# A change to a kernel

A Trainium2 kernel in raw Bass. Each change is traced through the code before it is run; then its result is given, and at the end why.

## The inputs

From the reference program:

~~~python
kernel_name = 'mk_xattn_seq_d4_seqx_r4_0947b1'
~~~

The reference program's inputs, by name, type and shape:

~~~text
x: float32 [4, 512, 256]
ctx_1024: float32 [4, 512, 256]
mask_BxSxS_ik0: int32 [4, 512, 512]
mask_BxSxS2_if1: int32 [4, 512, 512]
mask_BxSxS2_ik0: int32 [4, 512, 512]
L0_xattn_Wq1: float32 [16, 256, 16]
L0_xattn_Wk1: float32 [16, 256, 16]
L0_xattn_Wv1: float32 [16, 256, 16]
L0_xattn_Wq2: float32 [16, 256, 16]
L0_xattn_Wk2: float32 [16, 256, 16]
L0_xattn_Wv2: float32 [16, 256, 16]
L0_xattn_ln1_g: float32 [256]
L0_xattn_ln1_b: float32 [256]
L0_xattn_ln2_g: float32 [256]
L0_xattn_ln2_b: float32 [256]
L0_xattn_ln3_g: float32 [256]
L0_xattn_ln3_b: float32 [256]
L0_xattn_fc1_w: float32 [256, 256]
L0_xattn_fc1_b: float32 [256]
L0_xattn_fc2_w: float32 [256, 256]
L0_xattn_fc2_b: float32 [256]
L1_xattn_norm1_w: float32 [256]
L1_xattn_norm2_w: float32 [256]
L1_xattn_norm3_w: float32 [256]
L1_xattn_sa_wq: float32 [256, 256]
L1_xattn_sa_wk: float32 [256, 256]
L1_xattn_sa_wv: float32 [256, 256]
L1_xattn_sa_wo: float32 [256, 256]
L1_xattn_ca_wq: float32 [256, 256]
L1_xattn_ca_wk: float32 [256, 256]
L1_xattn_ca_wv: float32 [256, 256]
L1_xattn_ca_wo: float32 [256, 256]
L1_xattn_gate_w: float32 [8, 256]
L1_xattn_exp_w1: float32 [8, 1024, 256]
L1_xattn_exp_w2: float32 [8, 256, 1024]
L1_xattn_sh_w1: float32 [1024, 256]
L1_xattn_sh_w2: float32 [256, 1024]
L2_xattn_sa_wq: float32 [256, 256]
L2_xattn_sa_bq: float32 [256]
L2_xattn_sa_wk: float32 [256, 256]
L2_xattn_sa_bk: float32 [256]
L2_xattn_sa_wv: float32 [256, 256]
L2_xattn_sa_bv: float32 [256]
L2_xattn_sa_wo: float32 [256, 256]
L2_xattn_sa_bo: float32 [256]
L2_xattn_ca_wq: float32 [256, 256]
L2_xattn_ca_bq: float32 [256]
L2_xattn_ca_wk: float32 [256, 256]
L2_xattn_ca_bk: float32 [256]
L2_xattn_ca_wv: float32 [256, 256]
L2_xattn_ca_bv: float32 [256]
L2_xattn_ca_wo: float32 [256, 256]
L2_xattn_ca_bo: float32 [256]
L2_xattn_ff_w1: float32 [256, 1024]
L2_xattn_ff_b1: float32 [1024]
L2_xattn_ff_w2: float32 [1024, 256]
L2_xattn_ff_b2: float32 [256]
L2_xattn_ln1_g: float32 [256]
L2_xattn_ln1_b: float32 [256]
L2_xattn_ln2_g: float32 [256]
L2_xattn_ln2_b: float32 [256]
L2_xattn_ln3_g: float32 [256]
L2_xattn_ln3_b: float32 [256]
L3_xattn_Wq: float32 [256, 256]
L3_xattn_bq: float32 [256]
L3_xattn_Wk: float32 [256, 256]
L3_xattn_bk: float32 [256]
L3_xattn_Wv: float32 [256, 256]
L3_xattn_bv: float32 [256]
L3_xattn_gamma: float32 [256]
L3_xattn_beta: float32 [256]
~~~

## The kernel

This version passes the check below. Parts that the changes do not touch are left out, as marked.

~~~python
from contextlib import ExitStack
import concourse.bass as bass
from concourse import mybir
F32 = mybir.dt.float32
F32R = mybir.dt.float32r
BF16 = mybir.dt.bfloat16
I32 = mybir.dt.int32
U32 = mybir.dt.uint32
ALU = mybir.AluOpType
ACT = mybir.ActivationFunctionType
AX = mybir.AxisListType
B, S, D = 4, 512, 256
P = 128
KB = D // P
QT = S // P
NT = B * QT
E, HID = 8, 4 * D
HB = HID // P
SLOTS = 512
G = SLOTS // P
GS = 2 * G
BIG = float(2 ** 66)
WQ, WK, WV, WO, WEND = 0, 256, 512, 768, 1024
SELW = 512 + 64
class Stage:
    def __init__(self, name, dk=16, causal=False, mask=None, length=False, kv="self", rms=False,
                 wo=False, bias=False, ln=True, eps=1e-5):
        self.name, self.dk, self.causal, self.mask, self.length = name, dk, causal, mask, length
        self.kv, self.rms, self.wo, self.bias, self.ln, self.eps = kv, rms, wo, bias, ln, eps
        self.heads = D // dk
        self.slot = 2 * dk
        self.stack = 4 * dk
        self.per_stack = P // self.stack
        self.per_group = P // self.slot
        self.unit = self.per_group
        self.half = G * self.unit
        self.pairs = 2 * self.half
        self.later = 3 if wo else 1
        self.after = (8 if wo else 6) + self.later
        jobs = [("x", 0, "A"), ("x", 1, "D")]
        if kv == "mctx":
            jobs += [("c", 0, "A"), ("c", 1, "D")]
        half = [[(kind, g, "AD"[g % 2]) for g in range(n * G, (n + 1) * G)] for kind in "QK" for n in range(KB)]
        jobs += [("q", 0, "D"), ("q", 1, "D"), *half[0], ("k", 0, "D"), *half[1], ("k", 1, "D"), *half[2], *half[3]]
        self.jobs = jobs
        self.values = "DDDD" if bias else "ADAD"
    def width(self, qt):
        return (qt + 1) * P if self.causal else S
    def pair(self, i):
        u, r = i // self.unit, i % self.unit
        return u // G * 2 + 2 * r // self.unit, u % G * self.per_group + 2 * r % self.unit
    def place(self, i, e):
        qt, h0 = self.pair(i)
        return i // self.unit % 2, (h0 + e) % self.per_group, qt % 2
    def finishing(self, step, lag):
        for qt in range(QT):
            if step == (qt // 2 + 1) * self.half - 1 + lag + qt % 2 * self.later:
                return qt
def freed(jobs, n):
    return (sum(e == "A" for _, _, e in jobs[:n]), sum(e == "D" for _, _, e in jobs[:n]))
ATT = [
    Stage("L0 self", causal=True, length=True),
    Stage("L0 cross", length=True, kv="mctx"),
    Stage("L1 self", mask=0, rms=True, wo=True, ln=False),
    Stage("L1 cross", mask=1, kv="ctx", rms=True, wo=True, ln=False),
    Stage("L2 self", mask=2, wo=True, bias=True),
    Stage("L2 cross", mask=1, kv="ctx", wo=True, bias=True),
    Stage("L3", dk=32, causal=True, kv="ctx", bias=True, eps=1e-6),
]
class Feed:
    def __init__(self, hb, experts=1, masked=False):
        self.hb, self.experts, self.masked = hb, experts, masked
        self.norm = experts == 1
        self.width = hb * P * 2 * KB
        self.chunks = self.width // S
        self.blocks = QT * hb
        self.ahead = 2
FEED = {"f0": Feed(D // P, masked=True), "moe": Feed(HB, E + 1), "f2": Feed(HB)}
ORDER = ["a0", "a1", "f0", "a2", "a3", "moe", "a4", "a5", "f2", "a6"]
BLOCKS = [["a0", "a1"], ["f0"], ["a2", "a3"], ["moe"], ["a4", "a5"], ["f2"], ["a6"]]
PER_TURN = 2
TURNS = E // PER_TURN
PARTS = ((0, 0), (1, 0), (0, 1))
FEW = 2
class Signal:
    def __init__(self, sem, per, unit=1, after=None):
        self.sem, self.per, self.unit, self.base = sem, per, unit, {}
        total = self.start = 1 if unit == 1 else 0
        for st in ORDER:
            self.base[st] = total
            total += (per.get(st, 0) * B + (after or {}).get(st, 0)) * unit
        self.total = total
    def at(self, st, b, k):
        b, off = b if isinstance(b, tuple) else (b, 0)
        per = self.per.get(st, 0) * self.unit
        return b * per + (self.base[st] + off * per + k * self.unit)
def times(b, n, more=0):
    b, off = b if isinstance(b, tuple) else (b, 0)
    return b * n + (off * n + more)
def transition(prev, new):
    steps, jobs, out, total = [], [], [], 0
    if prev:
        a = ATT[int(prev[0][1:])]
        steps = [("step", *prev, k) for k in range(a.pairs, a.pairs + a.after)]
        total = len(steps)
    if new:
# ... lines 107 to 114 left out
def attention_items(eng, stages, st):
    n, a = stages.index(st), ATT[int(st[1:])]
    def steps(b, following):
        for k in range(a.pairs):
            if k == a.pairs // 4 and following:
                yield ("tokens", *following, 0)
            if k == a.pairs // 2 and following:
                yield ("norms", *following, 0)
            yield ("step", st, b, k)
            for t in (2 * k, 2 * k + 1) if k < 2 else ():
                yield ("value", st, b, t)
    if n == 0:
        yield ("tokens", st, 0, 0)
        yield ("norms", st, 0, 0)
    yield from transition((stages[n - 1], B - 1) if n else None, (st, 0))
# ... lines 130 to 138 left out
def build(nc, io, ctx):
    def sb(name, shape, dt):
        return ctx.enter_context(nc.sbuf_tensor(name, shape, dt))
    def sem(name):
        return ctx.enter_context(nc.semaphore(name))
    def signal(name, unit=1, after=None, **per):
        out = {}
        for key, n in per.items():
            for st in ORDER:
                if st == key or (key == "att" and st[0] == "a") or (key == "feed" and st[0] == "f"):
                    out[st] = n(st) if callable(n) else n
        return Signal(sem(name), out, unit, after)
    att = {f"a{n}": s for n, s in enumerate(ATT)}
    X = sb("X", [P, NT, D], F32)
# ... lines 153 to 162 left out
    identb = sb("identb", [P, P], BF16)
    causal = sb("causal", [P, P], BF16)
    gw = sb("gw", [P, KB, E], F32)
    norm3 = sb("norm3", [P, KB], F32)
# ... lines 167 to 179 left out
    SB = [ctx.enter_context(nc.psum_tensor(f"scores{n}", [P, 2, S], F32)) for n in range(2)]
    TB = [ctx.enter_context(nc.psum_tensor(f"turned{n}", [P, S], F32)) for n in range(2)]
    OB = ctx.enter_context(nc.psum_tensor("outputs", [P, S], F32))
    MB = ctx.enter_context(nc.psum_tensor("mixed", [P, S], F32))
    RING = [SB[n // 2][:, n % 2, :] for n in range(4)]
    OUTS = [TB[0], TB[1], OB, MB]
    def nA(st):
        return freed(att[st].jobs, 99)[0]
    def nD(st):
        return freed(att[st].jobs, 99)[1]
    def njob(st):
        return len(att[st].jobs)
    def npair(st):
        return att[st].pairs
    def with_wo(st):
        return QT if att[st].wo else 0
    def with_ln(st):
        return QT if att[st].ln else 0
    c_first = sem("c_first")
    c_const = sem("c_const")
# ... lines 200 to 210 left out
    c_maskb = signal("c_maskb", a2=1, a3=1, a4=1, a5=1)
    c_xs = signal("c_xs", att=1, after={"moe": QT})
    c_cs = signal("c_cs", a1=1)
    c_ss = signal("c_ss", a2=1, a3=1, after={"moe": QT})
# ... lines 215 to 219 left out
    c_VA = signal("c_VA", att=lambda st: att[st].values.count("A"))
    c_VD = signal("c_VD", att=lambda st: att[st].values.count("D"))
# ... lines 222 to 231 left out
    c_tD = signal("c_tD", att=npair)
    c_tA = signal("c_tA", att=npair)
    c_pv = signal("c_pv", att=2 * G)
    c_oT = signal("c_oT", att=2 * G)
# ... lines 236 to 244 left out
    c_xout = signal("c_xout", att=QT, feed=QT)
    def count(f):
        return {"moe": {"moe": f(FEED["moe"]) * PER_TURN},
                "rest": {"f0": f(FEED["f0"]), "f2": f(FEED["f2"]), "moe": f(FEED["moe"])}}
    def counted(name, f):
        n = count(f)
        return Signal(sem(name), n["moe"], 1, n["rest"])
# ... lines 252 to 269 left out
    def tile(b, qt):
        return X[:, bass.ds(times(b, QT, qt), 1), :].rearrange("p o d -> p (o d)")
    def wait_x(eng, st, b):
        before = ORDER[ORDER.index(st) - 1]
        if st == "a0":
            eng.wait_ge(*((c_x0, 16) if type(b) is int and b == 0 else (c_x, 16)))
        elif before == "moe":
            eng.wait_ge(c_hD.sem, c_hD.at(st, 0, 0))
        else:
            eng.wait_ge(c_xout.sem, c_xout.at(before, b, QT))
    def wait_weights(eng, n):
        eng.wait_ge(c_w[n % 2], 48 * (n // 2 + 1))
    def deviation(pool, st, b, qt, eps):
        r = qt % 2
        pool.wait_ge(c_var.sem, c_var.at(st, b, qt + 1))
        pool.tensor_tensor(ve[:, r, :], mv[:, r, 1:2], eps_of[eps], ALU.add)
        pool.drain()
        pool.tensor_tensor(rstd[:, r, :], ve[:, r, :], minus_half[:, 0:1], ALU.pow).then_inc(c_rstd.sem, 1)
    def gain(pool, st, b, qt, gamma, beta):
        pool.wait_ge(c_xh.sem, c_xh.at(st, b, qt + 1))
        pool.tensor_tensor(xh[:, qt % 2, :], xh[:, qt % 2, :], gamma, ALU.mult)
        pool.drain()
        pool.tensor_tensor(tile(b, qt), xh[:, qt % 2, :], beta, ALU.add).then_inc(c_xout.sem, 1)
    def moments(dve, st, b, qt):
        r = qt % 2
        dve.drain()
        dve.bn_stats(bn[:, r, :], y[:, r, :])
        dve.drain()
        dve.bn_aggr(mv[:, r, :], bn[:, r, :]).then_inc(c_var.sem, 1)
    def centre(dve, st, b, qt):
        r = qt % 2
        dve.wait_ge(c_rstd.sem, c_rstd.at(st, b, qt + 1))
        dve.wait_ge(c_xout.sem, c_xout.at(st, b, max(qt - 1, 0)))
        dve.tensor_scalar(xh[:, r, :], y[:, r, :], mv[:, r, 0:1], rstd[:, r, :], ALU.subtract,
                          ALU.mult).then_inc(c_xh.sem, 1)
    def load_expert(sp, st, e):
        f = FEED[st]
        if f.experts == 1:
            sp.dma_start(wcolf[:, 0:f.hb], io[f"{st}col"]).then_inc(c_rawb, 16)
            sp.dma_start(wrowf[:, :, :], io[f"{st}row"]).then_inc(c_rawb, 16)
        src = io[f"{st}w"] if f.experts == 1 else io[f"{st}w"][bass.ds(e, 1), :, :].rearrange("o p n -> (o p) n")
        sp.dma_start(raw[:, 0:f.width], src).then_inc(c_raw, 16)
    def attention_block(mem, stages):
        def sb(name, shape, dt):
            return mem.enter_context(nc.sbuf_tensor(f"{name}_{stages[0]}", shape, dt))
# ... lines 315 to 320 left out
        Q = sb("Q", [P, GS, S], F32R)
        K = sb("K", [P, GS, S], F32R)
        parts = sb("parts", [P, KB, 2, S], F32R)
        V = sb("V", [P, QT, SLOTS], F32)
        prob = sb("prob", [P, 3, 2, S], F32)
        probT = sb("probT", [P, 2, 4, QT, 2 * P], F32)
        selectf = probT[:, 0, :, :, :].rearrange("p s k n -> p (s k n)")[:, 0:2 * SELW].rearrange("p (a n) -> p a n", a=2)
        oT = sb("oT", [P, G, 2 * P], F32)
        o = sb("o", [P, D], F32)
# ... lines 330 to 343 left out
        def value_bank(t):
            return (OB, MB)[t % 2][:, 0:D]
        first, last = stages[0] == ORDER[0], stages[-1] == ORDER[-1]
        ones_at = {st: sum(s[0][0] == "a" for s in BLOCKS[:BLOCKS.index(stages) + 1]) for st in stages}
        @block.sync
        def _(sp):
            def weights(n):
                if n >= 2:
                    after = f"a{n - 1}"
                    sp.wait_ge(c_xout.sem, c_xout.at(after, 0, 0))
                    sp.wait_ge(c_pv.sem, c_pv.at(after, 0, 0))
                k = n % 2
                sp.dma_start(wt[:, k, :, :], io[f"w{n}"]).then_inc(c_w[k], 16)
                sp.dma_start(wcol[:, k, :], io[f"col{n}"]).then_inc(c_w[k], 16)
                sp.dma_start(wrow[:, k, :, :], io[f"row{n}"]).then_inc(c_w[k], 16)
# ... lines 359 to 372 left out
            if first:
                tokens = io["x"].rearrange("b (q p) d -> p (b q) d", p=P)
                sp.dma_start(X[:, 0:QT, :], tokens[:, 0:QT, :]).then_inc(c_x0, 16)
                for dst, name in ((identf, "identf"), (selectf, "select16")):
                    sp.dma_start(dst[(slice(None),) * len(dst.shape)], io[name]).then_inc(c_first, 16)
                weights(0)
                sp.dma_start(X[:, QT:NT, :], tokens[:, QT:NT, :]).then_inc(c_x, 16)
                for dst, name in ((identb, "identb"), (causal, "causal"), (selq, "selq"), (iota, "iota"), (gw, "gw"),
                                  (iota8, "iota8"), (norm3, "norm3")):
                    sp.dma_start(dst[(slice(None),) * len(dst.shape)], io[name]).then_inc(c_const, 16)
                weights(1)
            if stages == ["a6"]:
# ... lines 385 to 402 left out
        def _(pool):
            def stage_tokens(st, b):
                wait_x(pool, st, b)
                pool.wait_ge(c_job.sem, c_job.at(st, b, 0))
                tiles = X[:, bass.ds(times(b, QT), QT), :]
                if not att[st].rms:
                    pool.tensor_copy(xs, tiles).then_inc(c_xs.sem, 1)
                    return
                pool.tensor_tensor(xs, tiles, tiles, ALU.mult).then_inc(c_sq.sem, 1)
            def norms(st, b):
                tiles = X[:, bass.ds(times(b, QT), QT), :]
                pool.wait_ge(c_ss.sem, c_ss.at(st, b, 1))
                pool.tensor_tensor(rs4[:, :], ms[:, :], minus_half[:, :], ALU.pow)
                pool.drain()
                pool.tensor_tensor(xs, tiles, rs4[:, :].unsqueeze(2).to_broadcast([P, QT, D]), ALU.mult)\
                    .then_inc(c_xs.sem, 1)
            def weights(n):
                a, k = ATT[n], n % 2
                wait_weights(pool, n)
                wq = wt[:, k, :, WQ:WK]
                pool.tensor_scalar(wq, wq, -a.dk ** -0.5, None, ALU.mult)
                pool.tensor_scalar(wcol[:, k, 0:KB], wcol[:, k, 0:KB], -a.dk ** -0.5, None, ALU.mult)
                pool.drain()
                pool.sem_inc(c_ready, 1)
            def attention(item, st, b, n):
                a = att[st]
                k = int(st[1:]) % 2
                if item == "tokens":
                    stage_tokens(st, b)
                    if st == "a0" and type(b) is int:
                        weights(0)
                    if a.kv == "mctx":
                        pool.wait_ge(c_keep.sem, c_keep.at(st, b, 1))
                        pool.wait_ge(c_kv.sem, c_kv.at(st, b, 1))
                        pool.wait_ge(c_job.sem, c_job.at(st, b, 0))
                        pool.tensor_tensor(cs, cn, keep[:, 1, bass.ds(times(b, QT), QT)].unsqueeze(2)
                                           .to_broadcast([P, QT, D]), ALU.mult).then_inc(c_cs.sem, 1)
                if item == "norms" and a.rms:
                    norms(st, b)
                if item == "settled" and int(st[1:]) + 1 < len(ATT):
                    weights(int(st[1:]) + 1)
                if item == "mask" and a.mask is not None:
                    pool.wait_ge(c_mask.sem, c_mask.at(st, b, 1))
                    pool.wait_ge(c_max.sem, c_max.at(st, b, 0))
                    pool.sem_inc(c_masking, 1)
                    pool.tensor_scalar(maskb[:, :, :], maski[:, :, :], 0.0, BIG, ALU.is_equal, ALU.mult)\
                        .then_inc(c_maskb.sem, 1)
                if item == "step" and a.ln:
                    qt = a.finishing(n, 8 if a.wo else 6)
                    if qt is not None:
                        deviation(pool, st, b, qt, a.eps)
                        gain(pool, st, b, qt, wrow[:, k, 2, :], wrow[:, k, 3, :])
            if first:
                for s in (c_maskb, c_sq, c_xs, c_cs, c_rstd, c_xout):
                    pool.sem_inc(s.sem, s.start)
                for eps, column in eps_of.items():
                    pool.memset(column, eps)
                pool.memset(minus_half[:, :], -0.5)
                pool.drain()
            for st in stages:
                for entry in attention_items(pool, stages, st):
                    attention(*entry)
        @block.tensor
        def _(pe):
            def turn_tokens(out, src, kb):
                for qt in range(QT):
                    last = pe.transpose(out[:, qt * P:(qt + 1) * P], src[:, qt, kb * P:(kb + 1) * P],
                                        identf[:, :])
                return last
            def bank_free(st, b, jobs, j):
                if j >= 4:
                    fa, fd = freed(jobs, j - 3)
                    if jobs[j - 4][2] == "A":
                        pe.wait_ge(c_A.sem, c_A.at(st, b, fa))
                    else:
                        pe.wait_ge(c_D.sem, c_D.at(st, b, fd))
            def all_free(st, b, jobs, n):
                fa, fd = freed(jobs, n)
                pe.wait_ge(c_A.sem, c_A.at(st, b, fa))
                pe.wait_ge(c_D.sem, c_D.at(st, b, fd))
            def scores(st, a, b, i):
                qt, h0 = a.pair(i)
                w = a.width(qt)
                if i == 0:
                    all_free(st, b, a.jobs, len(a.jobs))
                    if a.length:
                        pe.wait_ge(c_pen.sem, c_pen.at(st, b, 1))
                for e in range(2):
                    s, g = (h0 + e) % a.per_stack, (h0 + e) // a.per_stack
                    rows = slice(s * a.stack, (s + 1) * a.stack)
                    out = SB[i % 2][:, e, 0:w]
                    if i >= 2:
                        pe.wait_ge(c_exp.sem, c_exp.at(st, b, 2 * i - 3 + e))
                    last = pe.matmul(out, Q[rows, g, qt * P:(qt + 1) * P], K[rows, g, 0:w],
                                     start=True, stop=not (a.causal or a.length))
                    if a.length:
                        last = pe.matmul(out, selh[:, h0 + e, :], pen[:, 0:w], start=False, stop=not a.causal)
                    if a.causal:
                        last = pe.matmul(out[:, w - P:w], identb[:, :], causal[:, :], start=False, stop=True)
                    last.then_inc(c_scores.sem, 1)
            def turns(st, a, b, i):
                qt, _ = a.pair(i)
                for e in range(2):
                    pe.wait_ge(c_exp.sem, c_exp.at(st, b, 2 * i + 1 + e))
                    free = c_tA if e else c_tD
                    pe.wait_ge(free.sem, free.at(st, b, i))
                    for kb in range(a.width(qt) // P):
                        last = pe.transpose(TB[e][:, kb * P:(kb + 1) * P],
                                            prob[:, i % 3, e, kb * P:(kb + 1) * P], identf[:, :])
                    last.then_inc(c_turn.sem, 1)
            def values(st, a, b, i):
                u = i // a.unit
                half, g = u // G, u % G
                pe.wait_ge(c_tD.sem, c_tD.at(st, b, i + 1))
                pe.wait_ge(c_tA.sem, c_tA.at(st, b, i + 1))
                if u == 0:
                    pe.wait_ge(c_VA.sem, c_VA.at(st, b, a.values.count("A")))
                    pe.wait_ge(c_VD.sem, c_VD.at(st, b, a.values.count("D")))
                pe.wait_ge(c_oT.sem, c_oT.at(st, b, u))
                for lo, hi in ((0, 1), (1, 2)) if a.causal else ((0, 2),):
                    blocks = a.width(2 * half + hi - 1) // P
                    for kb in range(blocks):
                        for s in range(a.per_group):
                            rows = slice(s * a.slot, (s + 1) * a.slot)
                            h = g * a.per_group + s
                            last = pe.matmul(OB[rows, lo * P:hi * P], V[:, kb, h * a.slot:(h + 1) * a.slot],
                                             probT[:, u % 2, s, kb, lo * P:hi * P], start=(kb == 0),
                                             stop=(kb == blocks - 1))
                last.then_inc(c_pv.sem, 1)
            def attention(item, st, b, n):
                a = att[st]
                k = int(st[1:]) % 2
                if item == "job":
                    kind, idx, _ = a.jobs[n]
                    bank = RING[n % 4]
                    if n == 0:
                        if type(b) is int and b == 0:
                            wait_weights(pe, int(st[1:]))
                            pe.wait_ge(c_ready, int(st[1:]) + 1)
                            pe.wait_ge(c_select, 1 + (st == "a6"))
                        all_free(st, b, a.jobs, 0)
                    if n in (0, 2) and not (st == "a0" and type(b) is int):
                        pe.wait_ge(c_exp.sem, c_exp.at(st, b, 0 if n else -2))
                    bank_free(st, b, a.jobs, n)
# ... lines 547 to 567 left out
                    elif kind in "QK":
                        block, c0 = idx // G, idx % G * P
                        shift = a.dk if kind == "Q" else 2 * a.dk
                        if c0 == 0:
                            all_free(st, b, a.jobs, a.jobs.index((kind.lower(), block, "D")) + 1)
                        for part in range(2):
                            c = c0 + 64 - part * shift
                            last = pe.matmul(bank, select[:, "QK".index(kind), c:c + P], parts[:, block, part, :],
                                             start=(part == 0), stop=(part == 1))
                    last.then_inc(c_job.sem, 1)
                if item == "value":
                    if n == 0:
                        pe.wait_ge(c_oT.sem, c_oT.at(st, b, 0))
                    if n == 1:
                        pe.wait_ge(c_o.sem, c_o.at(st, b, 0))
                        pe.wait_ge(c_yD.sem, c_yD.at(st, b, 0))
                    if n >= 2:
                        free = c_VA if a.values[n - 2] == "A" else c_VD
                        pe.wait_ge(free.sem, free.at(st, b, a.values[:n - 1].count(a.values[n - 2])))
                    src = xT if a.kv == "self" else kvT
                    for kb in range(KB):
# ... lines 589 to 591 left out
                if item == "length":
                    if st == "a0" and type(b) is int:
                        pe.wait_ge(c_const, 112)
                        pe.wait_ge(c_selh, 1)
                    all_free(st, b, a.jobs, len(a.jobs))
                    pe.wait_ge(c_qz.sem, c_qz.at(st, b, 1))
                    pe.wait_ge(c_o.sem, c_o.at(st, b, 0))
                    for g in range(GS):
                        last = pe.matmul(MB[0:32, :], qz[:, g, :], K[:, g, :], start=(g == 0), stop=(g == GS - 1))
                    last.then_inc(c_e0.sem, 1)
                if item == "step":
                    if n < a.pairs:
                        scores(st, a, b, n)
                    if 2 <= n < a.pairs + 2:
                        turns(st, a, b, n - 2)
                    i = n - 3
                    if 0 <= i < a.pairs and (i + 1) % a.unit == 0:
                        values(st, a, b, i)
                    qt = a.finishing(n, 5)
                    if qt is not None:
                        pe.wait_ge(c_oT.sem, c_oT.at(st, b, (qt // 2 + 1) * G))
                        pe.wait_ge(c_o.sem, c_o.at(st, b, qt))
                        if a.wo:
                            pe.wait_ge(c_yD.sem, c_yD.at(st, b, qt))
                        for g in range(G):
                            last = pe.transpose(MB[:, g * P:(g + 1) * P], oT[:, g, qt % 2 * P:(qt % 2 + 1) * P],
                                                identf[:, :])
                        last.then_inc(c_on.sem, 1)
                    qt = a.finishing(n, 6) if a.wo else None
                    if qt is not None:
                        pe.wait_ge(c_o.sem, c_o.at(st, b, qt + 1))
                        for kb in range(KB):
                            last = pe.transpose(MB[:, kb * P:(kb + 1) * P], o[:, kb * P:(kb + 1) * P],
                                                identf[:, :])
                        last.then_inc(c_ot.sem, 1)
                    qt = a.finishing(n, 7) if a.wo else None
                    if qt is not None:
                        pe.wait_ge(c_otn.sem, c_otn.at(st, b, qt + 1))
                        for kb in range(KB):
                            last = pe.matmul(MB[:, 0:D], oTn[:, kb, :], wt[:, k, kb, WO:WEND],
                                             start=(kb == 0), stop=(kb == KB - 1))
                        last.then_inc(c_y.sem, 1)
            if first:
                for s in (c_job, c_V, c_e0, c_scores, c_turn, c_pv, c_on, c_ot, c_y, c_turned, c_hid, c_h):
                    pe.sem_inc(s.sem, s.start)
                pe.wait_ge(c_first, 32)
            for st in stages:
                for entry in attention_items(pe, stages, st):
                    attention(*entry)
        @block.scalar
        def _(act):
            def attention(item, st, b, n):
                a = att[st]
                k = int(st[1:]) % 2
                if item == "job":
# ... lines 647 to 662 left out
                        if a.rms:
                            act.activation(xT[:, idx, :], bank, ACT.Identity, bias=0.0,
                                           scale=wcol[:, k, 4 + idx:5 + idx]).then_inc(c_A.sem, 1)
                        else:
                            act.activation(xT[:, idx, :], bank, ACT.Copy).then_inc(c_A.sem, 1)
                    elif kind == "c":
                        act.activation(kvT[:, idx, :], bank, ACT.Copy).then_inc(c_A.sem, 1)
                if item == "value" and a.values[n] == "A":
                    if n == 0:
                        act.wait_ge(c_ones, ones_at[st])
                    act.wait_ge(c_V.sem, c_V.at(st, b, n + 1))
                    act.activation(V[:, n, :].rearrange("p (h s) -> p h s", s=a.slot)[:, :, 0:a.dk],
                                   value_bank(n).rearrange("p (h s) -> p h s", s=a.dk), ACT.Copy)\
                        .then_inc(c_VA.sem, 1)
                if item == "step":
                    i = n - 4
                    if 0 <= i < a.pairs and (i + 1) % a.unit == 0:
                        u = i // a.unit
                        act.wait_ge(c_pv.sem, c_pv.at(st, b, u + 1))
                        act.wait_ge(c_on.sem, c_on.at(st, b, u // G * 2))
                        act.activation(oT[:, u % G, :], OB[:, 0:2 * P], ACT.Copy).then_inc(c_oT.sem, 1)
                    def exponentials(e):
                        t, _ = a.pair(n)
                        w = a.width(t)
                        if n >= 3:
                            act.wait_ge(c_turn.sem, c_turn.at(st, b, 2 * (n - 3) + 1 + e))
                        act.wait_ge(c_max.sem, c_max.at(st, b, 2 * n + 1 + e))
                        act.activation(prob[:, n % 3, e, 0:w], SB[n % 2][:, e, 0:w], ACT.Exp,
                                       bias=negm[:, n % 4, e:e + 1], scale=-1.0).then_inc(c_exp.sem, 1)
                    if n < a.pairs:
                        exponentials(0)
                    i = n - 2
                    if 0 <= i < a.pairs:
                        blocks, u = a.width(a.pair(i)[0]) // P, i // a.unit
                        buffer, slot, q = a.place(i, 1)
                        act.wait_ge(c_turn.sem, c_turn.at(st, b, 2 * i + 2))
                        if u >= 2:
                            act.wait_ge(c_pv.sem, c_pv.at(st, b, u - 1))
                        act.activation(probT[:, buffer, slot, 0:blocks, q * P:(q + 1) * P],
                                       TB[1][:, 0:blocks * P].rearrange("p (k n) -> p k n", k=blocks), ACT.Copy)\
                            .then_inc(c_tA.sem, 1)
                    if n < a.pairs:
                        exponentials(1)
                    qt = a.finishing(n, 6) if a.wo else None
                    if qt is not None:
                        act.wait_ge(c_ot.sem, c_ot.at(st, b, qt + 1))
                        act.wait_ge(c_y.sem, c_y.at(st, b, qt))
                        act.activation(oTn[:, :, :].rearrange("p k n -> p (k n)"), MB[:, 0:D], ACT.Copy)\
                            .then_inc(c_otn.sem, 1)
            if first:
                for s in (c_hi, c_A, c_VA, c_exp, c_tA, c_oT, c_otn, c_thigh, c_whigh, c_high):
                    act.sem_inc(s.sem, s.start)
                act.wait_ge(c_first, 32)
            if stages == ["a6"]:
                act.wait_ge(c_sel, 16)
            if first or last:
                act.activation(select[:, :, :], selectf, ACT.Copy).then_inc(c_select, 1)
            for st in stages:
                for entry in attention_items(act, stages, st):
                    attention(*entry)
        @block.vector
        def _(dve):
            def ones(a):
                dve.memset(V[:, :, :], 0.0)
                dve.drain()
                dve.memset(V[:, :, :].rearrange("p t (h s) -> p (t h) s", s=a.slot)[:, :, a.dk:a.dk + 1],
                            1.0).then_inc(c_ones, 1)
            def lengths(st, b):
# ... lines 731 to 744 left out
            def attention(item, st, b, n):
                a = att[st]
                k = int(st[1:]) % 2
                if item == "tokens":
                    if type(b) is int:
                        wait_weights(dve, int(st[1:]))
# ... lines 751 to 764 left out
                if item == "job":
# ... lines 766 to 769 left out
                    if kind in "qk":
                        hi = sum(x[0] in "qk" for x in a.jobs[:n + 1])
                        dve.wait_ge(c_hi.sem, c_hi.at(st, b, hi))
                        col = idx + (KB if kind == "k" else 0)
                        dve.scalar_tensor_tensor(
# ... lines 775 to 786 left out
                    elif kind == "c":
                        dve.tensor_copy(kvT[:, idx, :], bank).then_inc(c_D.sem, 1)
                if item == "value" and a.values[n] == "D":
                    dve.wait_ge(c_V.sem, c_V.at(st, b, n + 1))
                    dst = V[:, n, :].rearrange("p (h s) -> p h s", s=a.slot)[:, :, 0:a.dk]
                    src = value_bank(n).rearrange("p (h s) -> p h s", s=a.dk)
                    if a.bias:
                        dve.tensor_tensor(dst, src, wrow[:, k, 0, :].rearrange("p (h s) -> p h s", s=a.dk),
                                          ALU.add).then_inc(c_VD.sem, 1)
                    else:
                        dve.tensor_copy(dst, src).then_inc(c_VD.sem, 1)
                if item == "length":
                    if st == "a0" and type(b) is int:
# ... lines 800 to 803 left out
                if item == "step":
                    def minimum(e):
                        t, _ = a.pair(n)
                        dve.wait_ge(c_scores.sem, c_scores.at(st, b, 2 * n + 1 + e))
                        if a.mask is not None:
                            dve.sem_inc(c_seen, 1)
                        sc, out = SB[n % 2][:, e, 0:a.width(t)], negm[:, n % 4, e:e + 1]
                        if a.mask is None:
                            least = dve.tensor_reduce(out, sc, AX.X, ALU.min)
                        else:
                            least = dve.tensor_tensor_reduce(sc, sc, maskb[:, t, :], 1.0, BIG * 2, ALU.add,
                                                             ALU.min, out)
                        least.then_inc(c_max.sem, 1)
                    if n < a.pairs:
                        if a.mask is not None and n == 0:
                            dve.wait_ge(c_maskb.sem, c_maskb.at(st, b, 1))
                        minimum(0)
                    i = n - 2
                    if 0 <= i < a.pairs:
                        blocks, u = a.width(a.pair(i)[0]) // P, i // a.unit
                        buffer, slot, q = a.place(i, 0)
                        dve.wait_ge(c_turn.sem, c_turn.at(st, b, 2 * i + 1))
                        if u >= 2:
                            dve.wait_ge(c_pv.sem, c_pv.at(st, b, u - 1))
                        dve.tensor_copy(probT[:, buffer, slot, 0:blocks, q * P:(q + 1) * P],
                                        TB[0][:, 0:blocks * P].rearrange("p (k n) -> p k n", k=blocks))\
                            .then_inc(c_tD.sem, 1)
                    if n < a.pairs:
                        minimum(1)
                    qt = a.finishing(n, 5)
                    if qt is not None:
                        view = MB[:, :].rearrange("p (h s) -> p h s", s=a.slot)
                        r = rinv[:, 0:a.heads, :]
                        dve.wait_ge(c_on.sem, c_on.at(st, b, qt + 1))
                        dve.reciprocal(r, view[:, :, a.dk:a.dk + 1])
                        dve.drain()
                        if a.length:
                            dve.tensor_scalar(r, r, keep[:, int(st[1:]), bass.ds(times(b, QT, qt), 1)], None,
                                              ALU.mult)
                            dve.drain()
                        dve.tensor_tensor(o[:, :].rearrange("p (h s) -> p h s", s=a.dk), view[:, :, 0:a.dk],
                                          r.to_broadcast([P, a.heads, a.dk]), ALU.mult).then_inc(c_o.sem, 1)
                        if not a.wo:
                            dve.drain()
                            dve.tensor_tensor(y[:, qt % 2, :], o[:, :], tile(b, qt), ALU.add)
                            moments(dve, st, b, qt)
                    qt = a.finishing(n, 7) if a.wo else None
                    if qt is not None:
                        dve.wait_ge(c_y.sem, c_y.at(st, b, qt + 1))
                        if not a.ln:
                            dve.tensor_tensor(y[:, qt % 2, :], MB[:, 0:D], tile(b, qt), ALU.add)\
                                .then_inc(c_yD.sem, 1)
                            dve.drain()
                            dve.tensor_copy(tile(b, qt), y[:, qt % 2, :]).then_inc(c_xout.sem, 1)
                        else:
                            dve.tensor_tensor(junk[:, :], MB[:, 0:D], wrow[:, k, 1, :], ALU.add)\
                                .then_inc(c_yD.sem, 1)
                            dve.drain()
                            dve.tensor_tensor(y[:, qt % 2, :], junk[:, :], tile(b, qt), ALU.add)
                            moments(dve, st, b, qt)
                    qt = a.finishing(n, 8 if a.wo else 6) if a.ln else None
                    if qt is not None:
                        centre(dve, st, b, qt)
            if first:
                for s in (c_keep, c_ss, c_D, c_VD, c_qz, c_pen, c_max, c_tD, c_o, c_yD, c_var, c_xh, c_tlow,
                          c_wlow, c_low, c_hD):
                    dve.sem_inc(s.sem, s.start)
                dve.memset(pen[:, :], 0.0)
            ones(att[stages[0]])
            for st in stages:
                for entry in attention_items(dve, stages, st):
                    attention(*entry)
    def feed_block(mem, stages):
        st = stages[0]
        f = FEED[st]
        moe = st == "moe"
        def sb(name, shape, dt):
            return mem.enter_context(nc.sbuf_tensor(f"{name}_{st}", shape, dt))
        tokens = sb("tokens", [P, 2, KB, B * S], F32R)
        weights = sb("weights", [P, 2, 2, 2 * KB * HID], F32R)
        whole = sb("whole", [P, 2, S], F32)
# ... lines 885 to 894 left out
        block = mem.enter_context(nc.Block())
        def w1(slot, part, kb, n):
            c = kb * f.hb * P + n * P
            return weights[:, slot, part, c:c + P]
        def w2(slot, part, n):
            c = KB * f.hb * P + n * D
            return weights[:, slot, part, c:c + D]
        def chunk(q):
            return slice(q * S, (q + 1) * S)
        SPLIT = {6 + 3 * q: q for q in range(f.chunks)} if moe else {}
        def landed(it, more):
            before = {"f0": 0, "moe": 1, "f2": 1 + FEED["moe"].experts}[st]
            return it * (16 * PER_TURN) + 16 * (before + more + 1)
        @block.sync
        def _(sp):
            if moe:
                with sp.Fori(0, TURNS) as it:
                    for n in range(PER_TURN):
                        sp.wait_ge(c_wlow.sem, c_wlow.at(st, it, (n + 1) * f.chunks))
                        load_expert(sp, st, it * PER_TURN + (n + 1))
# ... lines 915 to 933 left out
        def _(pe):
            def turn(it, base, experts):
                total = experts * f.blocks
                for m in range(total + f.ahead):
                    if m < total:
                        slot, unit, n = m // f.blocks, m // f.hb % QT, m % f.hb
                        bank = RING[m % 4]
                        if m % f.blocks == 0:
                            pe.wait_ge(c_wlow.sem, c_wlow.at(st, it, (slot + 1) * f.chunks))
                        pe.wait_ge(c_high.sem, c_high.at(st, it, base + max(m - 3, 0)))
                        for kb in range(KB):
                            for a, c in PARTS:
                                last = pe.matmul(bank, w1(slot, a, kb, n), tokens[:, c, kb, unit * S:(unit + 1) * S],
                                                 start=(kb == 0 and (a, c) == PARTS[0]),
                                                 stop=(kb == KB - 1 and (a, c) == PARTS[-1]))
                        last.then_inc(c_hid.sem, 1)
                    i = m - f.ahead
                    if i >= 0:
                        slot, unit, n = i // f.blocks, i // f.hb, i % f.hb
                        pe.wait_ge(c_low.sem, c_low.at(st, it, base + i + 1))
                        for t in range(QT):
                            if n == 0:
                                pe.wait_ge(c_hD.sem, c_hD.at(st, it, max(unit - 1, 0) * QT + (t + 1 if unit else 0)))
                            for a, c in PARTS:
                                last = pe.matmul(OUTS[t][:, 0:D], hidden[:, i % 4, a, t * P:(t + 1) * P],
                                                 w2(slot, c, n), start=(n == 0 and (a, c) == PARTS[0]),
                                                 stop=(n == f.hb - 1 and (a, c) == PARTS[-1]))
                            if n == f.hb - 1:
                                last.then_inc(c_h.sem, 1)
            def logits(b):
# ... lines 964 to 966 left out
                for t in range(b * QT, (b + 1) * QT):
                    for kb in range(KB):
                        for a in range(2):
                            last = pe.matmul(OUTS[3][:, t * 2 * E:(t + 1) * 2 * E],
                                             tokens[:, a, kb, t * P:(t + 1) * P],
                                             gwp[:, kb, :, :].rearrange("p a e -> p (a e)"),
                                             start=(kb == 0 and a == 0), stop=(kb == KB - 1 and a == 1))
# ... lines 974 to 1002 left out
        def _(act):
            def split(it, slot, q, done):
                if q == 0:
                    act.wait_ge(c_raw, landed(it, done))
                act.activation(weights[:, slot, 0, chunk(q)], raw[:, chunk(q)], ACT.Copy).then_inc(c_whigh.sem, 1)
            def turn(it, experts):
                for m in range(experts * f.blocks):
                    slot, n, at = m // f.blocks, m % f.hb, m % f.blocks
                    act.wait_ge(c_hid.sem, c_hid.at(st, it, m + 1))
                    act.wait_ge(c_low.sem, c_low.at(st, it, max(m - 1, 0)))
# ... lines 1013 to 1018 left out
                    if experts > 1 and at in SPLIT:
                        split(it, 1 - slot, SPLIT[at], slot + 1)
            if moe:
                act.wait_ge(c_const, 112)
# ... lines 1023 to 1053 left out
        def _(dve):
            def split(it, slot, q):
                dve.wait_ge(c_whigh.sem, c_whigh.at(st, it, q + 1))
                q %= f.chunks
                dve.tensor_tensor(weights[:, slot, 1, chunk(q)], raw[:, chunk(q)],
                                  weights[:, slot, 0, chunk(q)].bitcast(F32), ALU.subtract)\
                    .then_inc(c_wlow.sem, 1)
            def add(it, unit, experts):
                for t in range(QT):
                    n = unit % QT * QT + t
                    dve.wait_ge(c_h.sem, c_h.at(st, it, unit * QT + t + 1))
                    if moe:
                        gate = (gates[:, bass.ds(it * PER_TURN + unit // QT, 1), n:n + 1]
# ... lines 1067 to 1082 left out
            def turn(it, experts):
                for m in range(experts * f.blocks):
                    slot, at = m // f.blocks, m % f.blocks
                    dve.wait_ge(c_high.sem, c_high.at(st, it, m + 1))
                    dve.tensor_tensor(hidden[:, m % 4, 1, :], whole[:, m % 2, :],
                                      hidden[:, m % 4, 0, :].bitcast(F32), ALU.subtract).then_inc(c_low.sem, 1)
                    if experts > 1 and at in SPLIT:
                        split(it, 1 - slot, SPLIT[at] + (slot + 1) * f.chunks)
                    i = m - f.ahead + 1
                    if i >= f.hb and i % f.hb == 0:
                        add(it, i // f.hb - 1, experts)
                add(it, experts * QT - 1, experts)
# ... lines 1095 to 1132 left out
            def mean_square(b):
                dve.drain()
                dve.wait_ge(c_sq.sem, c_sq.at(st, 0, b + 1))
                dve.tensor_reduce(ss[:, :], xs[:, b % 2, :, :], AX.X, ALU.add)
                dve.drain()
                if b >= 1:
                    dve.wait_ge(c_xs.sem, c_xs.at(st, 0, b))
                dve.tensor_scalar(ms[:, :], ss[:, :], 1.0 / D, 1e-5, ALU.mult, ALU.add).then_inc(c_ss.sem, 1)
# ... lines 1141 to 1164 left out
def kernel(**inputs):
# ... lines 1166 to 1169 left out
    v = {name: np.asarray(a) for name, a in inputs.items()}
    def rows(w):
        return w.reshape(-1, P, w.shape[-1]).transpose(1, 0, 2)
    def expert(w1, w2):
        return np.concatenate([rows(w1).reshape(P, -1), rows(w2).reshape(P, -1)], 1)
    zero = np.zeros(D, np.float32)
    zeros = np.zeros((D, D), np.float32)
    def heads(w):
        return w.transpose(1, 0, 2).reshape(D, D)
# ... lines 1179 to 1190 left out
    def spread(*vectors):
        return np.broadcast_to(np.stack(vectors)[None], (P, len(vectors), D))
# ... lines 1193 to 1195 left out
    for n, (wq, wk, wv, wo, bq, bk, bv, bo, g, be, nw) in enumerate(ws):
# ... lines 1197 to 1199 left out
    for st, w1, b1, w2, b2, g, be in (
            ("f0", v[L0 + "fc1_w"].T, v[L0 + "fc1_b"], v[L0 + "fc2_w"].T, v[L0 + "fc2_b"],
             v[L0 + "ln3_g"], v[L0 + "ln3_b"]),
            ("f2", v[L2 + "ff_w1"], v[L2 + "ff_b1"], v[L2 + "ff_w2"], v[L2 + "ff_b2"],
             v[L2 + "ln3_g"], v[L2 + "ln3_b"])):
# ... lines 1205 to 1226 left out
    io = {name: nc.dram_tensor(f"in_{name}", a.shape, mybir.dt.from_np(a.dtype), kind="ExternalInput").ap()
          for name, a in arrays.items()}
    io["out"] = nc.dram_tensor("out", (B, S, D), F32, kind="ExternalOutput").ap()
# ... lines 1230 to 1234 left out
~~~

## The check

Each version is built for the chip and then run in the instruction-level simulator with its race detector on. The run must end, and the outputs must be finite and agree with the reference within bounds. A version can fail by a data race, a semaphore race, a deadlock, NaN or inf, wrong values, a read of memory that it has not written, or a refusal by the build. The simulator fills memory that was never written with NaN and refuses most reads of bytes that still belong to an earlier tile.

## Change 1, to the kernel above

~~~diff
--- before.py
+++ after.py
@@ -36,7 +36,7 @@
         self.half = G * self.unit
         self.pairs = 2 * self.half
         self.later = 3 if wo else 1
-        self.after = (8 if wo else 6) + self.later
+        self.after = (9 if wo else 7) + self.later
         jobs = [("x", 0, "A"), ("x", 1, "D")]
         if kv == "mctx":
             jobs += [("c", 0, "A"), ("c", 1, "D")]
@@ -448,7 +448,7 @@
                     pool.tensor_scalar(maskb[:, :, :], maski[:, :, :], 0.0, BIG, ALU.is_equal, ALU.mult)\
                         .then_inc(c_maskb.sem, 1)
                 if item == "step" and a.ln:
-                    qt = a.finishing(n, 8 if a.wo else 6)
+                    qt = a.finishing(n, 9 if a.wo else 7)
                     if qt is not None:
                         deviation(pool, st, b, qt, a.eps)
                         gain(pool, st, b, qt, wrow[:, k, 2, :], wrow[:, k, 3, :])
@@ -510,25 +510,30 @@
                         last = pe.transpose(TB[e][:, kb * P:(kb + 1) * P],
                                             prob[:, i % 3, e, kb * P:(kb + 1) * P], identf[:, :])
                     last.then_inc(c_turn.sem, 1)
-            def values(st, a, b, i):
+            def values(st, a, b, i, part):
                 u = i // a.unit
                 half, g = u // G, u % G
-                pe.wait_ge(c_tD.sem, c_tD.at(st, b, i + 1))
-                pe.wait_ge(c_tA.sem, c_tA.at(st, b, i + 1))
-                if u == 0:
-                    pe.wait_ge(c_VA.sem, c_VA.at(st, b, a.values.count("A")))
-                    pe.wait_ge(c_VD.sem, c_VD.at(st, b, a.values.count("D")))
-                pe.wait_ge(c_oT.sem, c_oT.at(st, b, u))
-                for lo, hi in ((0, 1), (1, 2)) if a.causal else ((0, 2),):
-                    blocks = a.width(2 * half + hi - 1) // P
-                    for kb in range(blocks):
-                        for s in range(a.per_group):
-                            rows = slice(s * a.slot, (s + 1) * a.slot)
-                            h = g * a.per_group + s
-                            last = pe.matmul(OB[rows, lo * P:hi * P], V[:, kb, h * a.slot:(h + 1) * a.slot],
-                                             probT[:, u % 2, s, kb, lo * P:hi * P], start=(kb == 0),
-                                             stop=(kb == blocks - 1))
-                last.then_inc(c_pv.sem, 1)
+                if part == 0:
+                    pe.wait_ge(c_tD.sem, c_tD.at(st, b, i + 1))
+                    pe.wait_ge(c_tA.sem, c_tA.at(st, b, i + 1))
+                    if u == 0:
+                        pe.wait_ge(c_VA.sem, c_VA.at(st, b, a.values.count("A")))
+                        pe.wait_ge(c_VD.sem, c_VD.at(st, b, a.values.count("D")))
+                    pe.wait_ge(c_oT.sem, c_oT.at(st, b, u))
+                if a.causal:
+                    tokens, blocks = slice(part * P, (part + 1) * P), a.width(2 * half + part) // P
+                    todo = range(blocks)
+                else:
+                    tokens, blocks = slice(0, 2 * P), QT
+                    todo = range(part * 2, part * 2 + 2)
+                for kb in todo:
+                    for s in range(a.per_group):
+                        rows = slice(s * a.slot, (s + 1) * a.slot)
+                        h = g * a.per_group + s
+                        last = pe.matmul(OB[rows, tokens], V[:, kb, h * a.slot:(h + 1) * a.slot],
+                                         probT[:, u % 2, s, kb, tokens], start=(kb == 0), stop=(kb == blocks - 1))
+                if part == 1:
+                    last.then_inc(c_pv.sem, 1)
             def attention(item, st, b, n):
                 a = att[st]
                 k = int(st[1:]) % 2
@@ -604,10 +609,7 @@
                         scores(st, a, b, n)
                     if 2 <= n < a.pairs + 2:
                         turns(st, a, b, n - 2)
-                    i = n - 3
-                    if 0 <= i < a.pairs and (i + 1) % a.unit == 0:
-                        values(st, a, b, i)
-                    qt = a.finishing(n, 5)
+                    qt = a.finishing(n, 6)
                     if qt is not None:
                         pe.wait_ge(c_oT.sem, c_oT.at(st, b, (qt // 2 + 1) * G))
                         pe.wait_ge(c_o.sem, c_o.at(st, b, qt))
@@ -617,14 +619,18 @@
                             last = pe.transpose(MB[:, g * P:(g + 1) * P], oT[:, g, qt % 2 * P:(qt % 2 + 1) * P],
                                                 identf[:, :])
                         last.then_inc(c_on.sem, 1)
-                    qt = a.finishing(n, 6) if a.wo else None
+                    for part in range(2):
+                        i = n - 3 - part
+                        if 0 <= i < a.pairs and (i + 1) % a.unit == 0:
+                            values(st, a, b, i, part)
+                    qt = a.finishing(n, 7) if a.wo else None
                     if qt is not None:
                         pe.wait_ge(c_o.sem, c_o.at(st, b, qt + 1))
                         for kb in range(KB):
                             last = pe.transpose(MB[:, kb * P:(kb + 1) * P], o[:, kb * P:(kb + 1) * P],
                                                 identf[:, :])
                         last.then_inc(c_ot.sem, 1)
-                    qt = a.finishing(n, 7) if a.wo else None
+                    qt = a.finishing(n, 8) if a.wo else None
                     if qt is not None:
                         pe.wait_ge(c_otn.sem, c_otn.at(st, b, qt + 1))
                         for kb in range(KB):
@@ -675,7 +681,7 @@
                                    value_bank(n).rearrange("p (h s) -> p h s", s=a.dk), ACT.Copy)\
                         .then_inc(c_VA.sem, 1)
                 if item == "step":
-                    i = n - 4
+                    i = n - 5
                     if 0 <= i < a.pairs and (i + 1) % a.unit == 0:
                         u = i // a.unit
                         act.wait_ge(c_pv.sem, c_pv.at(st, b, u + 1))
@@ -703,7 +709,7 @@
                             .then_inc(c_tA.sem, 1)
                     if n < a.pairs:
                         exponentials(1)
-                    qt = a.finishing(n, 6) if a.wo else None
+                    qt = a.finishing(n, 7) if a.wo else None
                     if qt is not None:
                         act.wait_ge(c_ot.sem, c_ot.at(st, b, qt + 1))
                         act.wait_ge(c_y.sem, c_y.at(st, b, qt))
@@ -830,7 +836,7 @@
                             .then_inc(c_tD.sem, 1)
                     if n < a.pairs:
                         minimum(1)
-                    qt = a.finishing(n, 5)
+                    qt = a.finishing(n, 6)
                     if qt is not None:
                         view = MB[:, :].rearrange("p (h s) -> p h s", s=a.slot)
                         r = rinv[:, 0:a.heads, :]
@@ -847,7 +853,7 @@
                             dve.drain()
                             dve.tensor_tensor(y[:, qt % 2, :], o[:, :], tile(b, qt), ALU.add)
                             moments(dve, st, b, qt)
-                    qt = a.finishing(n, 7) if a.wo else None
+                    qt = a.finishing(n, 8) if a.wo else None
                     if qt is not None:
                         dve.wait_ge(c_y.sem, c_y.at(st, b, qt + 1))
                         if not a.ln:
@@ -861,7 +867,7 @@
                             dve.drain()
                             dve.tensor_tensor(y[:, qt % 2, :], junk[:, :], tile(b, qt), ALU.add)
                             moments(dve, st, b, qt)
-                    qt = a.finishing(n, 8 if a.wo else 6) if a.ln else None
+                    qt = a.finishing(n, 9 if a.wo else 7) if a.ln else None
                     if qt is not None:
                         centre(dve, st, b, qt)
             if first:
~~~

### Trace

1. The hunks, in order.
- `Stage.after`: 8/6 plus `later` becomes 9/7 plus `later`. Trailing step count: `wo` 11 to 12, others 7 to 8.
- Pool `deviation`/`gain`: lag 8/6 becomes 9/7 (`ve`, `rstd`, `xh`, X).
- PE `values` gains `part`. Its waits (`c_tD`, `c_tA`, `c_VA`, `c_VD`, `c_oT`) stay in part 0 and the `c_pv` increment goes to part 1. Causal stages split by query tile, others by `kb`. Memory: OB, V, probT.
- PE step: `c_on` transposes from lag 5 to 6 and before the value parts. Parts run at n-3 and n-4, `c_ot` at lag 7, `c_y` at lag 8 (MB).
- ACT: OB to `oT` copy from n-4 to n-5; `oTn` copy from lag 6 to 7.
- DVE: `o` from lag 5 to 6, `y` from 7 to 8, `centre` from 8/6 to 9/7.

2. Sizes. With dk=16: slot 32, `per_group` 4, unit 4, half 16, pairs 32. With dk=32 (L3): slot 64, unit 2, half 8, pairs 16. G is 4.

3. Are there enough trailing steps?
- dk=16 without `wo`: steps run to 32+8-1=39. `finishing(n, 7)` for qt=3 gives 31+7+1=39.
- `wo`: to 43, and 31+9+3=43.
- L3: to 23, and 15+7+1=23.
- Last `oT` copy: n=36, or 20 for L3.
- Last part 1: n=35, or 19.

Every event has its step.

4. Is the same product computed?
- Causal: the old halves (0,1) and (1,2) had `width(2*half+hi-1)`, and the new one has `width(2*half+part)`. Half 0 has 1 then 2 blocks, half 1 has 3 then 4, as before.
- Non-causal: part 0 does kb 0,1 and part 1 does kb 2,3. `start` falls at kb=0 and `stop` at kb=3. Each row slot `s` keeps its own 32 or 64 partitions, so its own quadrants.

5. Does anything disturb the open OB group between part 0 and part 1? The Trainium skill's PSUM page says `first_mm` clears the has_written bits of the whole bank in the written quadrants. A different matmul into OB with start=True would therefore break the sum.

Between n=i+3 and n=i+4 PE issues scores (SB), turns (TB), on/ot/y (MB) and, in the tail, jobs (`RING`, which is SB). The other OB writer in the attention blocks is `value_bank(0)` and `value_bank(2)`. Those items follow steps 0 and 1, before the first part 0 (n=4 or 6) and, for the next batch, after the last part 1. Lines of `transition` are left out, but its printed head takes the tail steps as one list for the stage change, and values come from the later loop.

In the causal case part 1's start clears bits while part 0's columns are already complete, and only bits are cleared. The group is intact.

6. Can ACT read OB early, or PE overwrite it? The copy of unit u waits `c_pv.at(st, b, u + 1)`, which part 1 alone increments. The TensorE page says matmuls complete in program order, so part 0 has finished too. The next unit's part 0 waits `c_oT.at(st, b, u)`. Part 1 needs no second wait: the copy of its own unit cannot start before its increment. No bank conflict on OB.

7. Is probT rewritten between the parts? DVE and ACT writing unit u wait `c_pv.at(st, b, u - 1)`, so unit u-2 is through part 1. Part 1 also relies on part 0's `c_tD`/`c_tA` waits, ahead of it on the same queue. For a next batch's units 0 and 1 there is no `c_pv` wait, but the copy waits for a `c_turn` whose transpose PE issues after the old part 1. That closes it.

8. Deadlock, tightest case L3. First trips: unit 0 (i=1) has part 0 at PE 4, part 1 at PE 5, ACT copy at step 6. Unit 1's part 0 is at PE 6 and needs that copy. ACT starts step 6 with the copy, needing only PE step 5. Scores(6) and turns(4) wait for exps of pair 4 and tA of pairs 0..3, from ACT steps up to 5. It moves.

DVE/ACT at step 2u+2 need part 1 of unit u-2, issued at PE 2u+1. It moves.

9. Middle trip, L3, oT reuse. Unit 4 (i=9): part 1 at PE 13, copy at ACT 14, which waits `c_on` = 2. The on of qt=1 is at 7+6+1=14. At PE 14 there is also part 0 of unit 5 (i=11), waiting `c_oT` = 5, which is that ACT copy. With values first this would be a cycle. The new code puts the `c_on` transposes before the part loop; they wait only `c_oT` 4 (ACT 12) and `c_o` 1 (DVE 13). So the chain is on(1), ACT copy, part 0: acyclic.

10. The same for `wo`, unit 4 (i=19): copy at ACT 24, needing on(1), at 15+6+3=24. PE 24 before it waits exps of pair 22 and tA through pair 21 (ACT 23). On(1) also needs `c_yD` 1: DVE 23, from `c_y` at PE 23, from `c_otn` at ACT 22, from `c_ot` at PE 22, from `c_o` at DVE 21. All earlier. For plain dk=16, on(1) is at 22, before ACT 24.

11. Are oT and MB safe? on(qt) reads oT after 4 or 8 copies: unit 3 (i=15) is copied at ACT 20 and on(0) is at 21. Unit 4 overwrites after `c_on` 2. In MB, on, o, ot, oTn, y and yD keep their mutual gaps and semaphore waits; all shifted by one. `deviation`, `centre` and `gain` shift together, with waits `c_var`, `c_rstd`, `c_xh` unchanged.

12. Tail against new jobs. Jobs use SB after `c_exp` covers all old exps. Q and K are not read by values. V is overwritten after `c_V`, behind all old parts on PE. The value item n=0 waits all old `c_oT`, n=1 all old `c_o` and `c_yD`. The `length` item waits all old `c_o`; its place and the merge of one extra step lie in the partly left out `transition` and `attention_items`. The step list is built from `a.after`, so all four engines see the same lengthened list.

13. The new operands are slices: `OB[rows, tokens]` up to 256 fp32 columns in one bank, and the matching probT slice. No space grows. `last` is bound in each part. `tokens` is a local name.

14. Forecast: the riskiest place is L3's step 14, where part 0 of unit 5 needs a copy that needs on(1). Moving the transposes before the part loop closes it. The split accumulation is closed by the lone `c_pv` increment in part 1. What remains is the unseen merge. A pass is expected.

Verdict before the run: it passes the check (chance of passing: 89 in 100).

### Result

The version passed the check.

## Why change 1 passed

A near version deadlocked:

~~~text
DeadlockException: Deadlock detected!
simulate(): machine quiescent with 32 timeline(s) still parked — deadlock:
  Core 0: PE waits for ACT, ACT waits for PE.
  The program has branches, so an instruction said to be still to come may never run.
  Core 0: PE is stuck at I-30051 (Matmult, kernel.py:533): c_oT (Sem138) is 197 and must be >= 198. ACT I-30805 
~~~

From that version to this one:

~~~diff
--- before.py
+++ after.py
@@ -610,8 +610,4 @@
                     if 2 <= n < a.pairs + 2:
                         turns(st, a, b, n - 2)
-                    for part in range(2):
-                        i = n - 3 - part
-                        if 0 <= i < a.pairs and (i + 1) % a.unit == 0:
-                            values(st, a, b, i, part)
                     qt = a.finishing(n, 6)
                     if qt is not None:
@@ -624,4 +620,8 @@
                                                 identf[:, :])
                         last.then_inc(c_on.sem, 1)
+                    for part in range(2):
+                        i = n - 3 - part
+                        if 0 <= i < a.pairs and (i + 1) % a.unit == 0:
+                            values(st, a, b, i, part)
                     qt = a.finishing(n, 7) if a.wo else None
                     if qt is not None:
~~~

The tightest place is step 14 of L3, where `unit` is 2. PE issues part 0 of unit 5 there (i = 11), and `values` waits `c_oT.at(st, b, u)`, five copies. The fifth is ACT's copy of unit 4 (i = 9), first in its step 14 by `i = n - 5`. It waits `c_on.at(st, b, u // G * 2)`, two output turns, and the second comes from PE's own step 14, since 7 + 6 + 1 = 14.

The code's rule: each engine works through its stream in order, so the `c_on` transposes must stand before the values that need the copy. Here `for part in range(2):` follows them. They need only four copies (ACT step 12) and `c_o` for qt 0 (DVE step 13), so the chain has no cycle.

The near version differs only in having that loop first. Its message fits: `c_oT` starts at 1 and gains 32 per attention stage, so L3 begins at 193. 197 is four copies of batch 0; 198 is what unit 5 wants. The message says PE and ACT wait for each other. ACT's line is cut, so its wait on `c_on` is likely.

In stages with `unit` 4 the second turn is at step 24 with `wo`, where no values fall, or at step 22 without it. There part 0 of unit 4 (i = 19) needs only four copies, none of which waits for a turn of its own batch. So the order closes a cycle only in L3.

The trace in hindsight. The forecast was right. Step 9 decided it: it found the same unit, the same count of five copies, and "With values first this would be a cycle", which the near run then showed as 197 against 198. One sentence of step 12 is too strong: job 0 waits `c_exp` at -2, all old exps but the last two, and only job 2 waits for all. Jobs 0 and 1 use `SB[0]` and the last pair, of odd index, is in `SB[1]`, so the step's conclusion holds. The result settles, for this check, the split accumulation in OB (steps 5 and 6), reuse of `probT` (step 7) and the tail against the next batch (step 12). Step 12, and part of step 5, rested on left-out lines of `transition` and `attention_items`. The run on the chip is not run.

To carry over. When a change shifts pipeline stages by a step, list for the smallest unit size what each engine does in the same step, in code order, and check that no wait needs another engine's work which itself needs something later in the waiting engine's stream.
